# A change to a kernel

A Trainium2 kernel in Tile. Each change is traced through the code before it is run; then its result is given, and at the end why.

## The kernel

This version passes the check below. Parts that the changes do not touch are left out, as marked.

~~~python
from collections import deque
from contextlib import ExitStack
import concourse.bass as bass
import concourse.tile as tile
from concourse import mybir
from concourse._compat import with_exitstack
from concourse.masks import make_identity
F32 = mybir.dt.float32
I32 = mybir.dt.int32
U32 = mybir.dt.uint32
AF = mybir.ActivationFunctionType
ALU = mybir.AluOpType
AX = mybir.AxisListType
PSUM = bass.MemoryType.PSUM
DRAM = bass.MemoryType.DRAM
P = 128
S = 512
D = 1024
NH = 16
DH = 64
NE = 16
F = 512
NS = S // P
NC = D // P
NFC = F // P
LN_EPS = 1e-5
HEAD_EPS = 1e-6
NEG = -1e30
LOWEST = -3e38
LAST = 3
SLOTS = 5
@with_exitstack
def flamingo_layer(
    ctx: ExitStack,
    tc: tile.TileContext,
    x: bass.AP,
    ctx_in: bass.AP,
    g_xattn: bass.AP,
    g_ffn: bass.AP,
    wi: bass.AP,
    bi: bass.AP,
    wf: bass.AP,
    bf: bass.AP,
    ln_scale: bass.AP,
    router_w: bass.AP,
    gate_w: bass.AP,
    up_w: bass.AP,
    down_w: bass.AP,
    sh_gate_w: bass.AP,
    sh_up_w: bass.AP,
    sh_down_w: bass.AP,
    out: bass.AP,
):
    nc = tc.nc
    B = x.shape[0]
    T = B * S
    NT = T // P
    NJ = 2 * T // P + NE - 1
    out_rows = out.rearrange("b s d -> (b s) d")
    def bcast(ap: bass.AP, axis: int, n: int) -> bass.AP:
        ap = ap.unsqueeze(axis)
        shape = list(ap.shape)
        shape[axis] = n
        return ap.to_broadcast(shape)
    const = ctx.enter_context(tc.tile_pool(name="const", bufs=1))
    dram = ctx.enter_context(tc.tile_pool(name="dram", bufs=1, space=DRAM))
    ident = const.tile([P, P], F32, name="ident")
    make_identity(nc, ident)
    mhalf = const.tile([P, NH], F32, name="mhalf")
    nc.gpsimd.memset(mhalf, -0.5)
    gates_t = const.tile([P, 2], F32, name="gates_t")
    nc.sync.dma_start(gates_t[:, 0:1], g_xattn.unsqueeze(0).to_broadcast([P, 1]))
    nc.sync.dma_start(gates_t[:, 1:2], g_ffn.unsqueeze(0).to_broadcast([P, 1]))
    tg = const.tile([P, 2], F32, name="tg")
    nc.scalar.activation(tg, gates_t, AF.Tanh)
    tgx, tgf = tg[:, 0:1], tg[:, 1:2]
    logits = const.tile([P, NT, NE], F32, name="logits")
    mean2 = const.tile([P, NT], F32, name="mean2")
    rstd2 = const.tile([P, NT], F32, name="rstd2")
    x1_d = [dram.tile([P, D], F32, name=f"x1_d{i}") for i in range(NT)]
    base_d = [dram.tile([P, D], F32, name=f"base_d{i}") for i in range(NT)]
    yT_d = [dram.tile([P, NC * P], F32, name=f"yT_d{i}") for i in range(NT)]
    y_d = dram.tile([T, D], F32, name="y_d")
    nm_d = [dram.tile([NH, P], F32, name=f"nm_d{i}") for i in range(NT)]
    e_d = [dram.tile([NH, P], F32, name=f"e_d{i}") for i in range(NT)]
    routed_d = dram.tile([NJ * P, D], F32, name="routed_d")
    def inverse_deviation(pool, mv, eps: float, shape, out_ap=None):
        ve = pool.tile(shape, F32, tag="ve", name="ve")
        nc.gpsimd.tensor_scalar(ve, mv, eps, None, ALU.add)
        if out_ap is None:
            out_ap = pool.tile(shape, F32, tag="rstd", name="rstd")
        nc.gpsimd.tensor_tensor(out_ap, ve, mhalf[:, : shape[1]], ALU.pow)
        return out_ap
    def row_stats(pool, row):
        st = pool.tile([P, 2, 6], F32, tag="bst", name="bst")
        for k in range(2):
            nc.vector.bn_stats(st[:, k, :], row[:, k * 512 : (k + 1) * 512])
        mv = pool.tile([P, 2], F32, tag="bmv", name="bmv")
        nc.vector.bn_aggr(mv, st.rearrange("p a b -> p (a b)"))
        return mv
    ps = ctx.enter_context(tc.tile_pool(name="ps", bufs=2, space=PSUM))
    rs = ctx.enter_context(tc.tile_pool(name="rs", bufs=1))
    class Unit:
        def __init__(self, run, load=None):
            self.run, self.load = run, load
        def ready(self):
            if self.load is not None:
                self.load()
                self.load = None
    units: deque[Unit] = deque()
    def fill(n: int = 1):
        for _ in range(n):
            if not units:
                return
            unit = units.popleft()
            unit.ready()
            for k in range(min(2, len(units))):
                units[k].ready()
            unit.run()
    def shared_pair(pool, j: int, gate_up, down, store):
        st: dict = {}
        def load_y():
            st["yT"] = pool.tile([P, NC, 2 * P], F32, tag="yT2", name="yT2", bufs=2)
            for t in range(2):
                nc.sync.dma_start(
                    st["yT"][:, :, t * P : (t + 1) * P],
                    yT_d[2 * j + t].rearrange("p (c t) -> p c t", t=P),
                )
        def load_chunk(k: int):
            if k == 0:
                load_y()
            st[k] = gate_up(k)
        def chunk(k: int):
            if k == 0:
                st["hT"] = pool.tile([P, 2 * NFC, 2 * P], F32, tag="hT2", name="hT2", bufs=1)
            wg, wu = st.pop(k)
            pg = ps.tile([P, 2, 2 * P], F32, tag="g", name="pgu")
            for n, w in enumerate((wg, wu)):
                for c in range(NC):
                    nc.tensor.matmul(
                        pg[:, n, :], lhsT=w[:, c, :], rhs=st["yT"][:, c, :],
                        start=(c == 0), stop=(c == NC - 1),
                    )
            act = pool.tile([P, 2 * P], F32, tag="act", name="act", bufs=2)
            nc.scalar.activation(act, pg[:, 0, :], AF.Silu)
            nc.vector.tensor_mul(st["hT"][:, k, :], act, pg[:, 1, :])
        def load_row(t: int):
            st["row", t] = pool.tile([P, D], F32, tag="base", name="base", bufs=2)
            nc.sync.dma_start(st["row", t], x1_d[2 * j + t])
        def project_down(t: int, half: int):
            cols = slice(half * 512, (half + 1) * 512)
            po = ps.tile([P, 512], F32, tag="o", name="pso")
            for k in range(2 * NFC):
                nc.tensor.matmul(
                    po, lhsT=st["hT"][:, k, t * P : (t + 1) * P], rhs=down(k)[:, cols],
                    start=(k == 0), stop=(k == 2 * NFC - 1),
                )
            row = st["row", t]
            nc.vector.scalar_tensor_tensor(row[:, cols], po, tgf, row[:, cols], ALU.mult, ALU.add)
            if half == 1:
                store(2 * j + t, row)
        us = [Unit(lambda k=k: chunk(k), lambda k=k: load_chunk(k)) for k in range(2 * NFC)]
        for t in range(2):
            us.append(Unit(lambda t=t: project_down(t, 0), lambda t=t: load_row(t)))
            us.append(Unit(lambda t=t: project_down(t, 1)))
        return us
    early = ExitStack()
    sh = early.enter_context(tc.tile_pool(name="sh", bufs=1, side="right"))
    sh_down = sh.tile([P, 2 * NFC, D], F32, name="sh_down")
    def stream(k: int):
        cols = slice(k * P, (k + 1) * P)
        wg = sh.tile([P, NC, P], F32, tag="swg", name="swg", bufs=2)
        nc.sync.dma_start(wg, sh_gate_w[:, cols].rearrange("(c p) f -> p c f", p=P))
        wu = sh.tile([P, NC, P], F32, tag="swu", name="swu", bufs=2)
        nc.sync.dma_start(wu, sh_up_w[:, cols].rearrange("(c p) f -> p c f", p=P))
        return wg, wu
    def keep_base(i: int, row):
        nc.sync.dma_start(base_d[i], row)
    with ExitStack() as actx:
        ac = actx.enter_context(tc.tile_pool(name="ac", bufs=1))
        setup = ExitStack()
        su = setup.enter_context(tc.tile_pool(name="su", bufs=1))
        w3 = su.tile([P, 3 * NC, 48], F32, name="w3")
# ... lines 184 to 186 left out
        wgt = ac.tile([P, 2 * NC, 48], F32, name="wgt")
        nc.vector.tensor_copy(wgt[:, 0:NC, :], w3[:, 0:NC, :])
        nc.vector.tensor_add(wgt[:, NC:, :], w3[:, NC : 2 * NC, :], w3[:, 2 * NC :, :])
        bias_i = ac.tile([NH, 1], F32, name="bias_i")
        bias_f = ac.tile([NH, 1], F32, name="bias_f")
        nc.sync.dma_start(bias_i, bi.unsqueeze(1))
        nc.sync.dma_start(bias_f, bf.unsqueeze(1))
        ones = ac.tile([NH, P], F32, name="ones")
        nc.gpsimd.memset(ones, 1.0)
        lnsc = ac.tile([P, D], F32, name="lnsc")
        nc.sync.dma_start(lnsc, ln_scale.unsqueeze(0).to_broadcast([P, D]))
        nc.vector.tensor_scalar(lnsc, lnsc, tgx, None, ALU.mult)
        negmask = ac.tile([P, P], F32, name="negmask")
# ... lines 200 to 204 left out
        rw = su.tile([NE, D], F32, name="rw")
        nc.sync.dma_start(rw, router_w)
        rwT = ac.tile([P, NC, NE], F32, name="rwT")
        prw = ps.tile([P, NC, NE], F32, tag="tr", name="prw")
# ... lines 209 to 212 left out
        vs = [ac.tile([P, NH, DH + 1], F32, name=f"v{k}") for k in range(2)]
        for v in vs:
            nc.gpsimd.memset(v[:, :, DH : DH + 1], 1.0)
        state = ac.tile([P, NH // 2, 2 * (DH + 1)], F32, name="state")
        nc.gpsimd.memset(state, 0.0)
        wk = actx.enter_context(tc.tile_pool(name="wk", bufs=2))
        sm = actx.enter_context(tc.tile_pool(name="sm", bufs=3))
        gt = actx.enter_context(tc.tile_pool(name="gt", bufs=2))
        nc.sync.dma_start(sh_down, sh_down_w.rearrange("(c p) d -> p c d", p=P))
        def transposed(dst, src_of, copies):
            for half in range(2):
                pt = ps.tile([P, 4, P], F32, tag="tr", name="pt")
                for k in range(4):
                    nc.tensor.transpose(pt[:, k, :], src_of(half * 4 + k), ident)
                copies[half](dst[:, half * 4 : half * 4 + 4, :], pt)
# ... lines 228 to 230 left out
        def load(i: int):
            q = toks[i] = Tok()
            b, c = i // NS, i % NS
            q.x = wk.tile([P, D], F32, tag="x", name="x_sb", bufs=3)
            nc.sync.dma_start(q.x, x[b, c * P : (c + 1) * P, :])
            q.kv = wk.tile([P, D], F32, tag="kv", name="kv")
            nc.sync.dma_start(q.kv, ctx_in[b, c * P : (c + 1) * P, :])
        def normed(row, mean, rstd):
            o = wk.tile([P, D], F32, tag="row", name="row", bufs=2)
            nc.vector.tensor_scalar(o, row, mean, rstd, ALU.subtract, ALU.mult)
            return o
        def prep_norm(i: int):
            q = toks[i]
            mv = row_stats(sm, q.x)
            rstd = inverse_deviation(sm, mv[:, 1:2], LN_EPS, [P, 1])
            q.xn = normed(q.x, mv[:, 0:1], rstd)
            q.v = vs[i % 2]
            nc.gpsimd.tensor_copy(q.v[:, :, 0:DH], q.kv.rearrange("p (h d) -> p h d", d=DH))
        def prep_queries(i: int):
            q = toks[i]
            q.qT = wk.tile([P, NC, P], F32, tag="qT", name="qT")
            transposed(q.qT, lambda c: q.xn[:, c * P : (c + 1) * P], [nc.scalar.copy] * 2)
        def prep_keys(i: int):
            q = toks[i]
            q.kT = wk.tile([P, NC, P], F32, tag="kT", name="kT")
            transposed(q.kT, lambda c: q.kv[:, c * P : (c + 1) * P], [nc.vector.tensor_copy] * 2)
        def prep_gates(i: int):
            q, last, first = toks[i], i % NS == NS - 1, i % NS == 0
            pg = ps.tile([48, P], F32, tag="tr", name="pg")
# ... lines 260 to 265 left out
            def row(name, bufs=2):
                return gt.tile([NH, P], F32, tag=name, name=name, bufs=bufs)
# ... lines 268 to 297 left out
            q.d = wk.tile([P, NH, P], F32, tag="d", name="d")
            nc.sync.dma_start(q.d, nm_d[i].unsqueeze(0).to_broadcast([P, NH, P]))
            if not first:
# ... lines 301 to 303 left out
                q.eb = wk.tile([P, NC, P], F32, tag="eb", name="eb")
# ... lines 305 to 318 left out
        def prep_columns(i: int):
            q, last, first = toks[i], i % NS == NS - 1, i % NS == 0
            n = len(q.gates)
            pc = ps.tile([P, 3, NH], F32, tag="tr", name="pc")
            for k, g in enumerate(q.gates):
                nc.tensor.transpose(pc[:, k, :], g, ident[:NH, :NH])
            q.cols = sm.tile([P, 3, NH], F32, tag="cols", name="cols", bufs=2)
            nc.vector.tensor_copy(q.cols[:, 0:n, :], pc[:, 0:n, :])
            if not first:
                q.decay = sm.tile([P, NC], F32, tag="decay", name="decay", bufs=2)
# ... lines 329 to 332 left out
            if not last:
                q.wv = wk.tile([P, NH, DH + 1], F32, tag="wv", name="wv", bufs=1)
# ... lines 335 to 340 left out
        def scores(i: int, g: int):
            q = toks[i]
            banks = [ps.tile([P, 4, P], F32, tag="a", name="psc") for _ in range(2)]
# ... lines 344 to 354 left out
        def values(i: int, g: int):
            q, first = toks[i], i % NS == 0
            if g == 0:
                q.u = wk.tile([P, NH, DH + 1], F32, tag="u", name="u_sb", bufs=1)
            pav = ps.tile([P, 4, DH + 1], F32, tag="o", name="pav")
# ... lines 360 to 373 left out
        def grow(i: int, g: int):
# ... lines 375 to 380 left out
            pst = ps.tile([P, 2, 2 * E1], F32, tag="o", name="pst")
# ... lines 382 to 395 left out
        def head_norm(i: int):
            q = toks[i]
            nrm = sm.tile([P, NH], F32, tag="nrm", name="nrm")
# ... lines 399 to 405 left out
            tot = sm.tile([P, NH], F32, tag="tot", name="tot")
            nc.vector.reduce_sum(tot, hv, AX.X)
            nc.vector.scalar_tensor_tensor(hv, bcast(tot, 2, DH), -1.0 / DH, hv, ALU.mult, ALU.add)
            sq = wk.tile([P, NH, DH], F32, tag="sq", name="sq", bufs=1)
            nc.scalar.activation(sq, hv, AF.Square)
            var = sm.tile([P, NH], F32, tag="var", name="var")
            nc.vector.reduce_sum(var, sq, AX.X)
            nc.gpsimd.tensor_scalar(var, var, 1.0 / DH, HEAD_EPS, ALU.mult, ALU.add)
            rstd = sm.tile([P, NH], F32, tag="hrstd", name="hrstd")
# ... lines 415 to 418 left out
            nc.gpsimd.tensor_tensor(xs, xs, hv, ALU.add)
        def finish_rows(i: int):
            q = toks[i]
            nc.sync.dma_start(x1_d[i], q.x)
            mv = row_stats(sm, q.x)
            rstd = inverse_deviation(sm, mv[:, 1:2], LN_EPS, [P, 1])
            q.y = normed(q.x, mv[:, 0:1], rstd)
            nc.sync.dma_start(y_d[i * P : (i + 1) * P, :], q.y)
        def finish_route(i: int):
            q = toks[i]
            yT = wk.tile([P, NC, P], F32, tag="yT", name="yT", bufs=1)
            transposed(
                yT, lambda c: q.y[:, c * P : (c + 1) * P], [nc.scalar.copy, nc.vector.tensor_copy]
            )
            nc.sync.dma_start(yT_d[i], yT.rearrange("p c t -> p (c t)"))
            pl = ps.tile([P, NE], F32, tag="tr", name="pl")
            for c in range(NC):
                nc.tensor.matmul(
                    pl, lhsT=yT[:, c, :], rhs=rwT[:, c, :], start=(c == 0), stop=(c == NC - 1)
                )
            nc.vector.tensor_copy(logits[:, i, :], pl)
            if i % 2 == 1 and i // 2 < NT // 2 - LAST:
                units.extend(shared_pair(sh, i // 2, stream, lambda k: sh_down[:, k, :], keep_base))
# ... lines 442 to 448 left out
        for i in range(NT):
            nxt, last = i + 1 < NT, i % NS == NS - 1
            if nxt:
                prep_norm(i + 1)
# ... lines 453 to 484 left out
    wts = ctx.enter_context(tc.tile_pool(name="wts", bufs=2))
    loaded = []
    def weights(gate: bass.AP, up: bass.AP):
        wg = wts.tile([P, NC, F], F32, tag="wg", name="wg")
        wu = wts.tile([P, NC, F], F32, tag="wu", name="wu")
        nc.sync.dma_start(wg, gate)
        loaded.append(nc.sync.dma_start(wu, up).ins)
        return wg, wu
    slot_i = rs.tile([P, 2, NT], I32, name="slot_i")
    wtop = rs.tile([P, 2, NT], F32, name="wtop")
    tok_i = rs.tile([P, NJ], I32, name="tok_i")
    exp_i = rs.tile([1, NJ], I32, name="exp_i")
    def routing():
        with tc.tile_pool(name="rt", bufs=1, side="right") as rt:
            _routing(rt)
    def _routing(rt):
        def big(name, tag=None):
            return rt.tile([P, NT, NE], F32, tag=tag or name, name=name)
        def iota(name, n, base, step, mult):
            t = rt.tile([P, n], I32, tag="iota_i", name=name + "_i")
            nc.gpsimd.iota(t, pattern=[[step, n]], base=base, channel_multiplier=mult)
            o = rt.tile([P, n], F32, name=name)
            nc.gpsimd.tensor_copy(o, t)
            return o
        col_e = iota("col_e", NE, 0, 1, 0)
        col_p = iota("col_p", P, 0, 1, 0)
        col_j = iota("col_j", NJ, 0, 1, 0)
        col_full = iota("col_full", NT, 0, P, 0)
        tokid = iota("tokid", NT, 0, P, 1)
        ones_p = rt.tile([P, P], F32, name="ones_p")
        nc.gpsimd.memset(ones_p, 1.0)
        before = rt.tile([P, P], F32, name="before")
        nc.gpsimd.affine_select(
            out=before, in_=ones_p, compare_op=ALU.is_gt, fill=0.0, base=0,
            pattern=[[1, P]], channel_multiplier=-1,
        )
        ones_l = rt.tile([P, max(NT, NE)], F32, name="ones_l")
        nc.gpsimd.memset(ones_l, 1.0)
        prob = big("prob")
        red = rt.tile([P, NT], F32, name="red")
        nc.vector.reduce_max(red, logits, AX.X)
# ... lines 526 to 530 left out
        top = rt.tile([P, NT, 8], F32, name="top")
        top_at = rt.tile([P, NT, 8], U32, name="top_at")
# ... lines 533 to 535 left out
        at = rt.tile([P, 2, NT], F32, name="at")
# ... lines 537 to 550 left out
        pin = ps.tile([P, NT, NE], F32, tag="tr", name="pin")
        nc.tensor.matmul(pin.rearrange("p i e -> p (i e)"), lhsT=before, rhs=both.rearrange("p i e -> p (i e)"), start=True, stop=True)
        ptot = ps.tile([P, NT, NE], F32, tag="tr", name="ptot")
        nc.tensor.matmul(ptot.rearrange("p i e -> p (i e)"), lhsT=ones_p, rhs=both.rearrange("p i e -> p (i e)"), start=True, stop=True)
        tots = rt.tile([P, NE, NT], F32, name="tots")
        nc.vector.tensor_copy(tots, ptot.rearrange("p i e -> p e i"))
        upto = rt.tile([P, NE, NT], F32, name="upto")
        for e in range(NE):
            nc.vector.tensor_tensor_scan(upto[:, e, :], ones_l[:, :NT], tots[:, e, :], 0.0, ALU.mult, ALU.add)
        full = rt.tile([P, NE, NT], F32, tag="full", name="full")
        count = upto[:, :, NT - 1 : NT].rearrange("p e o -> p (e o)")
        nc.vector.tensor_tensor(full, bcast(count, 2, NT), bcast(col_full, 1, NE), ALU.is_gt)
        ntile = rt.tile([P, NE], F32, name="ntile")
        nc.vector.reduce_sum(ntile, full, AX.X)
        end = rt.tile([P, NE], F32, name="end")
        nc.vector.tensor_tensor_scan(end, ones_l[:, :NE], ntile, 0.0, ALU.mult, ALU.add)
        start = rt.tile([P, NE], F32, name="start")
        nc.vector.tensor_sub(start, end, ntile)
        nc.vector.tensor_scalar(start, start, float(P), None, ALU.mult)
        nc.vector.tensor_sub(upto, upto, tots)
        nc.vector.tensor_tensor(upto, upto, bcast(start, 2, NT), ALU.add)
        pos = big("pos")
        nc.vector.tensor_tensor(pos, pin, upto.rearrange("p e i -> p i e"), ALU.add)
        slot = rt.tile([P, 2, NT], F32, name="slot")
        for k in range(2):
            nc.vector.tensor_mul(hot[k], hot[k], pos)
            nc.vector.reduce_sum(slot[:, k, :], hot[k], AX.X)
        nc.vector.tensor_copy(slot_i, slot)
        past = rt.tile([1, NJ, NE], F32, name="past")
        nc.vector.tensor_tensor(past, bcast(end[0:1, :], 1, NJ), bcast(col_j[0:1, :], 2, NE), ALU.is_le)
        expert = rt.tile([1, NJ], F32, name="expert")
        nc.vector.reduce_sum(expert, past, AX.X)
        nc.vector.tensor_scalar(expert, expert, float(NE - 1), None, ALU.min)
        nc.vector.tensor_copy(exp_i, expert)
        hi_i = rt.tile([P, 2, NT], I32, name="hi_i")
        lo_i = rt.tile([P, 2, NT], I32, name="lo_i")
        nc.vector.tensor_scalar(hi_i, slot_i, 7, None, ALU.arith_shift_right)
        nc.vector.tensor_scalar(lo_i, slot_i, P - 1, None, ALU.bitwise_and)
        hi = rt.tile([P, 2, NT], F32, name="hi")
        lo = rt.tile([P, 2, NT], F32, name="lo")
        nc.vector.tensor_copy(hi, hi_i)
        nc.vector.tensor_copy(lo, lo_i)
        ptok = ps.tile([P, NJ], F32, tag="tr", name="ptok")
        for n in range(2 * NT):
            k, i = n // NT, n % NT
            place = rt.tile([P, P], F32, tag="place", name="place", bufs=3)
            nc.vector.tensor_scalar(place, col_p, lo[:, k, i : i + 1], None, ALU.is_equal)
            which = rt.tile([P, NJ], F32, tag="which", name="which", bufs=3)
            nc.vector.tensor_scalar(
                which, col_j, hi[:, k, i : i + 1], tokid[:, i : i + 1], ALU.is_equal, ALU.mult
            )
            nc.tensor.matmul(ptok, lhsT=place, rhs=which, start=(n == 0), stop=(n == 2 * NT - 1))
        nc.vector.tensor_copy(tok_i, ptok)
    routing()
    fill(len(units))
    early.close()
    mv_ = ctx.enter_context(tc.tile_pool(name="moe", bufs=2))
    wtd = ctx.enter_context(tc.tile_pool(name="wtd", bufs=2))
    def weights_down(down: bass.AP):
        wd = wtd.tile([P, NFC, D], F32, tag="wd", name="wd")
        loaded.append(nc.sync.dma_start(wd, down).ins)
        return wd
    def rows_transposed(row):
        xT = mv_.tile([P, NC, P], F32, tag="xT", name="xT")
        for half in range(2):
            pt = ps.tile([P, 4, P], F32, tag="tr", name="ptx")
            for k in range(4):
                c = half * 4 + k
                nc.tensor.transpose(pt[:, k, :], row[:, c * P : (c + 1) * P], ident)
            nc.scalar.copy(xT[:, half * 4 : half * 4 + 4, :], pt)
        return xT
    def hidden(xT, wg, wu):
        pg = ps.tile([P, F], F32, tag="g", name="pgate")
        pu = ps.tile([P, F], F32, tag="a", name="pup")
        for c in range(NC):
            nc.tensor.matmul(pg, lhsT=xT[:, c, :], rhs=wg[:, c, :], start=(c == 0), stop=(c == NC - 1))
            nc.tensor.matmul(pu, lhsT=xT[:, c, :], rhs=wu[:, c, :], start=(c == 0), stop=(c == NC - 1))
        hid = mv_.tile([P, F], F32, tag="hid", name="hid", bufs=2)
        nc.scalar.activation(hid, pg, AF.Silu)
        nc.vector.tensor_mul(hid, hid, pu)
        return hid
    def project(hid, wd, out):
        pt = ps.tile([P, NFC, P], F32, tag="tr", name="pth")
        for c in range(NFC):
            nc.tensor.transpose(pt[:, c, :], hid[:, c * P : (c + 1) * P], ident)
        hT = mv_.tile([P, NFC, P], F32, tag="hT", name="hT")
        nc.vector.tensor_copy(hT, pt)
        for half in range(2):
            cols = slice(half * 512, (half + 1) * 512)
            po = ps.tile([P, 512], F32, tag="o", name="po")
            for c in range(NFC):
                nc.tensor.matmul(
                    po, lhsT=hT[:, c, :], rhs=wd[:, c, cols], start=(c == 0), stop=(c == NFC - 1)
                )
            out(half, cols, po)
    def expert_of(j: int):
        with tc.issue_after(loaded[-1]):
            return nc.sync.value_load(exp_i[0:1, j : j + 1], min_val=0, max_val=NE - 1)
    def expert_weights(j: int):
        if loaded:
            e = bass.ds(expert_of(j), 1)
        else:
            e = bass.ds(nc.sync.value_load(exp_i[0:1, j : j + 1], min_val=0, max_val=NE - 1), 1)
        return weights(
            gate_w[e].rearrange("o (c p) f -> p (o c) f", p=P),
            up_w[e].rearrange("o (c p) f -> p (o c) f", p=P),
        )
    def expert_down(j: int):
        return weights_down(down_w[bass.ds(expert_of(j), 1)].rearrange("o (c p) d -> p (o c) d", p=P))
    def gathered(src, index):
        t = mv_.tile([P, D], F32, tag="gat", name="gat", bufs=4)
        nc.gpsimd.indirect_dma_start(
            out=t, out_offset=None, in_=src[:], in_offset=bass.IndirectOffsetOnAxis(ap=index, axis=0)
        )
        return t
    gat = {j: gathered(y_d, tok_i[:, j : j + 1]) for j in range(2)}
    wgu = {j: expert_weights(j) for j in range(2)}
    wdn = {0: expert_down(0)}
    xTs = {0: rows_transposed(gat.pop(0))}
    hids = {}
    for j in range(NJ + 1):
        if j + 2 < NJ:
            gat[j + 2] = gathered(y_d, tok_i[:, j + 2 : j + 3])
        if j + 1 < NJ:
            xTs[j + 1] = rows_transposed(gat.pop(j + 1))
        if j < NJ:
            hids[j] = hidden(xTs.pop(j), *wgu.pop(j))
        if j >= 1:
            yo = mv_.tile([P, D], F32, tag="yo", name="yo")
            def evict(half, cols, po, yo=yo):
                (nc.scalar.copy if half == 0 else nc.vector.tensor_copy)(yo[:, cols], po)
            project(hids.pop(j - 1), wdn.pop(j - 1), evict)
            nc.scalar.dma_start(routed_d[(j - 1) * P : j * P, :], yo)
        if j + 2 < NJ:
            wgu[j + 2] = expert_weights(j + 2)
        if 1 <= j + 1 < NJ:
            wdn[j + 1] = expert_down(j + 1)
    def combine(i: int, row=None):
        if row is None:
            row = mv_.tile([P, D], F32, tag="sum", name="sum", bufs=3)
            nc.sync.dma_start(row, base_d[i])
        for k in range(2):
            r = gathered(routed_d, slot_i[:, k, i : i + 1])
            nc.vector.scalar_tensor_tensor(row, r, wtop[:, k, i : i + 1], row, ALU.mult, ALU.add)
        nc.scalar.dma_start(out_rows[i * P : (i + 1) * P, :], row)
    halves = []
    for k in range(2):
        cols = slice(k * F, (k + 1) * F)
        wg, wu = weights(
            sh_gate_w[:, cols].rearrange("(c p) f -> p c f", p=P),
            sh_up_w[:, cols].rearrange("(c p) f -> p c f", p=P),
        )
        halves.append((wg, wu, weights_down(sh_down_w[cols, :].rearrange("(c p) d -> p c d", p=P))))
    def held(k: int):
        wg, wu, _ = halves[k // NFC]
        cols = slice(k % NFC * P, (k % NFC + 1) * P)
        return wg[:, :, cols], wu[:, :, cols]
    for j in range(NT // 2 - LAST, NT // 2):
        units.extend(shared_pair(mv_, j, held, lambda k: halves[k // NFC][2][:, k % NFC, :], combine))
    todo = deque(range(NT - 2 * LAST))
    n = len(units)
    while units:
        fill()
        while todo and len(todo) > len(units) * (NT - 2 * LAST) // n:
            combine(todo.popleft())
_INS = [
    "x", "ctx_2048", "g_xattn", "g_ffn",
# ... lines 718 to 721 left out
def kernel(**inputs):
# ... lines 723 to 729 left out
    for name in _INS:
        a = _np.ascontiguousarray(inputs[name])
        arrays[f"in_{name}_dram"] = a
        args.append(
            nc.dram_tensor(f"in_{name}_dram", a.shape, _mybir.dt.from_np(a.dtype), kind="ExternalInput").ap()
        )
    shape = inputs["x"].shape
    args.append(nc.dram_tensor("out_0_dram", shape, _mybir.dt.float32, kind="ExternalOutput").ap())
# ... lines 738 to 742 left out
~~~

## The check

Each version is built for the chip and then run in the instruction-level simulator with its race detector on. The run must end, and the outputs must be finite and agree with the reference within bounds. A version can fail by a data race, a semaphore race, a deadlock, NaN or inf, wrong values, a read of memory that it has not written, or a refusal by the build. The simulator fills memory that was never written with NaN and refuses most reads of bytes that still belong to an earlier tile. Tile gives a tile its slot at its first write; tiles of one tag take their slots in the order in which the code first writes them, while other ready work may be reordered; a deadlock over slots is found when the kernel is built.

## Change 1, to the kernel above

~~~diff
--- before.py
+++ after.py
@@ -27,6 +27,9 @@
 HEAD_EPS = 1e-6
 NEG = -1e30
 LOWEST = -3e38
+CAP = 576
+TILES = -(-CAP // P)
+WIDE = 512
 LAST = 3
 SLOTS = 5
 @with_exitstack
@@ -55,7 +58,8 @@
     B = x.shape[0]
     T = B * S
     NT = T // P
-    NJ = 2 * T // P + NE - 1
+    NOV = (2 * T - 2 * CAP) // P + 2
+    NJ = NE * TILES + NOV
     out_rows = out.rearrange("b s d -> (b s) d")
     def bcast(ap: bass.AP, axis: int, n: int) -> bass.AP:
         ap = ap.unsqueeze(axis)
@@ -83,7 +87,7 @@
     y_d = dram.tile([T, D], F32, name="y_d")
     nm_d = [dram.tile([NH, P], F32, name=f"nm_d{i}") for i in range(NT)]
     e_d = [dram.tile([NH, P], F32, name=f"e_d{i}") for i in range(NT)]
-    routed_d = dram.tile([NJ * P, D], F32, name="routed_d")
+    routed_d = dram.tile([2 * T + NJ * P, D], F32, name="routed_d")
     def inverse_deviation(pool, mv, eps: float, shape, out_ap=None):
         ve = pool.tile(shape, F32, tag="ve", name="ve")
         nc.gpsimd.tensor_scalar(ve, mv, eps, None, ALU.add)
@@ -117,10 +121,10 @@
             for k in range(min(2, len(units))):
                 units[k].ready()
             unit.run()
-    def shared_pair(pool, j: int, gate_up, down, store):
+    def shared_pair(pool, tags, j: int, gate_up, down, store):
         st: dict = {}
         def load_y():
-            st["yT"] = pool.tile([P, NC, 2 * P], F32, tag="yT2", name="yT2", bufs=2)
+            st["yT"] = pool.tile([P, NC, 2 * P], F32, tag=tags[0], name="yT2", bufs=2)
             for t in range(2):
                 nc.sync.dma_start(
                     st["yT"][:, :, t * P : (t + 1) * P],
@@ -132,7 +136,7 @@
             st[k] = gate_up(k)
         def chunk(k: int):
             if k == 0:
-                st["hT"] = pool.tile([P, 2 * NFC, 2 * P], F32, tag="hT2", name="hT2", bufs=1)
+                st["hT"] = pool.tile([P, 2 * NFC, 2 * P], F32, tag=tags[1], name="hT2", bufs=tags[3])
             wg, wu = st.pop(k)
             pg = ps.tile([P, 2, 2 * P], F32, tag="g", name="pgu")
             for n, w in enumerate((wg, wu)):
@@ -145,7 +149,7 @@
             nc.scalar.activation(act, pg[:, 0, :], AF.Silu)
             nc.vector.tensor_mul(st["hT"][:, k, :], act, pg[:, 1, :])
         def load_row(t: int):
-            st["row", t] = pool.tile([P, D], F32, tag="base", name="base", bufs=2)
+            st["row", t] = pool.tile([P, D], F32, tag=tags[2], name="base", bufs=2 + (tags[2] == "yo"))
             nc.sync.dma_start(st["row", t], x1_d[2 * j + t])
         def project_down(t: int, half: int):
             cols = slice(half * 512, (half + 1) * 512)
@@ -438,7 +442,7 @@
                 )
             nc.vector.tensor_copy(logits[:, i, :], pl)
             if i % 2 == 1 and i // 2 < NT // 2 - LAST:
-                units.extend(shared_pair(sh, i // 2, stream, lambda k: sh_down[:, k, :], keep_base))
+                units.extend(shared_pair(sh, ("yT2", "hT2", "base", 1), i // 2, stream, lambda k: sh_down[:, k, :], keep_base))
         load(0)
         prep_norm(0)
         prep_queries(0)
@@ -483,17 +487,23 @@
         fill()
         finish_route(NT - 1)
     wts = ctx.enter_context(tc.tile_pool(name="wts", bufs=2))
-    loaded = []
     def weights(gate: bass.AP, up: bass.AP):
         wg = wts.tile([P, NC, F], F32, tag="wg", name="wg")
         wu = wts.tile([P, NC, F], F32, tag="wu", name="wu")
         nc.sync.dma_start(wg, gate)
-        loaded.append(nc.sync.dma_start(wu, up).ins)
+        nc.sync.dma_start(wu, up)
         return wg, wu
-    slot_i = rs.tile([P, 2, NT], I32, name="slot_i")
+    def expert_weights(e: int):
+        return weights(
+            gate_w[e].rearrange("(c p) f -> p c f", p=P), up_w[e].rearrange("(c p) f -> p c f", p=P)
+        )
+    wgu = {e: expert_weights(e) for e in range(2)}
     wtop = rs.tile([P, 2, NT], F32, name="wtop")
     tok_i = rs.tile([P, NJ], I32, name="tok_i")
-    exp_i = rs.tile([1, NJ], I32, name="exp_i")
+    row_i = rs.tile([P, NJ], I32, name="row_i")
+    exp_i = rs.tile([1, NOV], I32, name="exp_i")
+    nov_i = rs.tile([1, 1], I32, name="nov_i")
+    wide_i = rs.tile([1, NE], I32, name="wide_i")
     def routing():
         with tc.tile_pool(name="rt", bufs=1, side="right") as rt:
             _routing(rt)
@@ -509,7 +519,9 @@
         col_e = iota("col_e", NE, 0, 1, 0)
         col_p = iota("col_p", P, 0, 1, 0)
         col_j = iota("col_j", NJ, 0, 1, 0)
+        col_own = iota("col_own", NE, 0, TILES * P, 0)
         col_full = iota("col_full", NT, 0, P, 0)
+        spare = iota("spare", NJ, 2 * T, P, 1)
         tokid = iota("tokid", NT, 0, P, 1)
         ones_p = rt.tile([P, P], F32, name="ones_p")
         nc.gpsimd.memset(ones_p, 1.0)
@@ -557,29 +569,40 @@
         upto = rt.tile([P, NE, NT], F32, name="upto")
         for e in range(NE):
             nc.vector.tensor_tensor_scan(upto[:, e, :], ones_l[:, :NT], tots[:, e, :], 0.0, ALU.mult, ALU.add)
+        count = upto[:, :, NT - 1 : NT].rearrange("p e o -> p (e o)")
+        wide = rt.tile([1, NE], F32, name="wide")
+        nc.vector.tensor_scalar(wide, count[0:1, :], float(WIDE), None, ALU.is_gt)
+        nc.vector.tensor_copy(wide_i, wide)
+        past = rt.tile([P, NE], F32, name="past")
+        nc.vector.tensor_scalar(past, count, -float(CAP), None, ALU.add)
         full = rt.tile([P, NE, NT], F32, tag="full", name="full")
-        count = upto[:, :, NT - 1 : NT].rearrange("p e o -> p (e o)")
-        nc.vector.tensor_tensor(full, bcast(count, 2, NT), bcast(col_full, 1, NE), ALU.is_gt)
+        nc.vector.tensor_tensor(full, bcast(past, 2, NT), bcast(col_full, 1, NE), ALU.is_gt)
         ntile = rt.tile([P, NE], F32, name="ntile")
         nc.vector.reduce_sum(ntile, full, AX.X)
         end = rt.tile([P, NE], F32, name="end")
         nc.vector.tensor_tensor_scan(end, ones_l[:, :NE], ntile, 0.0, ALU.mult, ALU.add)
-        start = rt.tile([P, NE], F32, name="start")
-        nc.vector.tensor_sub(start, end, ntile)
-        nc.vector.tensor_scalar(start, start, float(P), None, ALU.mult)
+        nc.vector.tensor_copy(nov_i, end[0:1, NE - 1 : NE])
+        shift = rt.tile([P, NE], F32, name="shift")
+        nc.vector.tensor_sub(shift, end, ntile)
+        nc.vector.tensor_scalar(shift, shift, float(P), float(NE * TILES * P - CAP), ALU.mult, ALU.add)
+        nc.vector.tensor_sub(shift, shift, col_own)
         nc.vector.tensor_sub(upto, upto, tots)
-        nc.vector.tensor_tensor(upto, upto, bcast(start, 2, NT), ALU.add)
         pos = big("pos")
         nc.vector.tensor_tensor(pos, pin, upto.rearrange("p e i -> p i e"), ALU.add)
+        over = big("over")
+        nc.vector.scalar_tensor_tensor(over, pos, float(CAP), bcast(shift, 1, NT), ALU.is_ge, ALU.mult)
+        nc.vector.tensor_add(pos, pos, over)
+        nc.vector.tensor_tensor(pos, pos, bcast(col_own, 1, NT), ALU.add)
         slot = rt.tile([P, 2, NT], F32, name="slot")
+        slot_i = rt.tile([P, 2, NT], I32, name="slot_i")
         for k in range(2):
             nc.vector.tensor_mul(hot[k], hot[k], pos)
             nc.vector.reduce_sum(slot[:, k, :], hot[k], AX.X)
         nc.vector.tensor_copy(slot_i, slot)
-        past = rt.tile([1, NJ, NE], F32, name="past")
-        nc.vector.tensor_tensor(past, bcast(end[0:1, :], 1, NJ), bcast(col_j[0:1, :], 2, NE), ALU.is_le)
-        expert = rt.tile([1, NJ], F32, name="expert")
-        nc.vector.reduce_sum(expert, past, AX.X)
+        done = rt.tile([1, NOV, NE], F32, name="done")
+        nc.vector.tensor_tensor(done, bcast(end[0:1, :], 1, NOV), bcast(col_j[0:1, :NOV], 2, NE), ALU.is_le)
+        expert = rt.tile([1, NOV], F32, name="expert")
+        nc.vector.reduce_sum(expert, done, AX.X)
         nc.vector.tensor_scalar(expert, expert, float(NE - 1), None, ALU.min)
         nc.vector.tensor_copy(exp_i, expert)
         hi_i = rt.tile([P, 2, NT], I32, name="hi_i")
@@ -590,6 +613,9 @@
         lo = rt.tile([P, 2, NT], F32, name="lo")
         nc.vector.tensor_copy(hi, hi_i)
         nc.vector.tensor_copy(lo, lo_i)
+        rowid = rt.tile([P, 2, NT], F32, name="rowid")
+        for k in range(2):
+            nc.vector.tensor_scalar(rowid[:, k, :], tokid, float(k * T + 1), None, ALU.add)
         ptok = ps.tile([P, NJ], F32, tag="tr", name="ptok")
         for n in range(2 * NT):
             k, i = n // NT, n % NT
@@ -597,10 +623,20 @@
             nc.vector.tensor_scalar(place, col_p, lo[:, k, i : i + 1], None, ALU.is_equal)
             which = rt.tile([P, NJ], F32, tag="which", name="which", bufs=3)
             nc.vector.tensor_scalar(
-                which, col_j, hi[:, k, i : i + 1], tokid[:, i : i + 1], ALU.is_equal, ALU.mult
+                which, col_j, hi[:, k, i : i + 1], rowid[:, k, i : i + 1], ALU.is_equal, ALU.mult
             )
             nc.tensor.matmul(ptok, lhsT=place, rhs=which, start=(n == 0), stop=(n == 2 * NT - 1))
-        nc.vector.tensor_copy(tok_i, ptok)
+        none = rt.tile([P, NJ], F32, name="none")
+        nc.vector.tensor_scalar(none, ptok, 0.0, None, ALU.is_equal)
+        dest = rt.tile([P, NJ], F32, name="dest")
+        nc.vector.scalar_tensor_tensor(dest, ptok, -1.0, none, ALU.add, ALU.add)
+        second = rt.tile([P, NJ], F32, name="second")
+        nc.vector.tensor_scalar(second, dest, float(T), -float(T), ALU.is_ge, ALU.mult)
+        nc.vector.tensor_add(second, second, dest)
+        nc.vector.tensor_copy(tok_i, second)
+        nc.vector.tensor_mul(none, none, spare)
+        nc.vector.tensor_add(dest, dest, none)
+        nc.vector.tensor_copy(row_i, dest)
     routing()
     fill(len(units))
     early.close()
@@ -608,89 +644,172 @@
     wtd = ctx.enter_context(tc.tile_pool(name="wtd", bufs=2))
     def weights_down(down: bass.AP):
         wd = wtd.tile([P, NFC, D], F32, tag="wd", name="wd")
-        loaded.append(nc.sync.dma_start(wd, down).ins)
+        nc.sync.dma_start(wd, down)
         return wd
-    def rows_transposed(row):
-        xT = mv_.tile([P, NC, P], F32, tag="xT", name="xT")
+    def expert_down(e: int):
+        return weights_down(down_w[e].rearrange("(c p) d -> p c d", p=P))
+    def gathered(src, index):
+        t = mv_.tile([P, D], F32, tag="gat", name="gat", bufs=6)
+        nc.gpsimd.indirect_dma_start(
+            out=t[: index.shape[0], :], out_offset=None, in_=src[:],
+            in_offset=bass.IndirectOffsetOnAxis(ap=index, axis=0),
+        )
+        return t
+    def scattered(index, row):
+        nc.gpsimd.indirect_dma_start(
+            out=routed_d[:], out_offset=bass.IndirectOffsetOnAxis(ap=index, axis=0),
+            in_=row, in_offset=None,
+        )
+    def widths(k: int):
+        return min(P, CAP - k * P)
+    gat = {}
+    xTs = {}
+    def gather(e: int, k: int):
+        if e < NE:
+            j = e * TILES + k
+            gat[e, k] = gathered(y_d, tok_i[: widths(k), j : j + 1])
+    def transpose_rows(e: int, k: int):
+        if e == NE:
+            return
+        if k == 0:
+            xTs[e] = mv_.tile([P, NC, CAP], F32, tag="xT", name="xT")
+        row, n = gat.pop((e, k)), widths(k)
         for half in range(2):
             pt = ps.tile([P, 4, P], F32, tag="tr", name="ptx")
-            for k in range(4):
-                c = half * 4 + k
-                nc.tensor.transpose(pt[:, k, :], row[:, c * P : (c + 1) * P], ident)
-            nc.scalar.copy(xT[:, half * 4 : half * 4 + 4, :], pt)
-        return xT
-    def hidden(xT, wg, wu):
-        pg = ps.tile([P, F], F32, tag="g", name="pgate")
-        pu = ps.tile([P, F], F32, tag="a", name="pup")
-        for c in range(NC):
-            nc.tensor.matmul(pg, lhsT=xT[:, c, :], rhs=wg[:, c, :], start=(c == 0), stop=(c == NC - 1))
-            nc.tensor.matmul(pu, lhsT=xT[:, c, :], rhs=wu[:, c, :], start=(c == 0), stop=(c == NC - 1))
-        hid = mv_.tile([P, F], F32, tag="hid", name="hid", bufs=2)
-        nc.scalar.activation(hid, pg, AF.Silu)
-        nc.vector.tensor_mul(hid, hid, pu)
-        return hid
-    def project(hid, wd, out):
-        pt = ps.tile([P, NFC, P], F32, tag="tr", name="pth")
-        for c in range(NFC):
-            nc.tensor.transpose(pt[:, c, :], hid[:, c * P : (c + 1) * P], ident)
-        hT = mv_.tile([P, NFC, P], F32, tag="hT", name="hT")
-        nc.vector.tensor_copy(hT, pt)
-        for half in range(2):
-            cols = slice(half * 512, (half + 1) * 512)
-            po = ps.tile([P, 512], F32, tag="o", name="po")
-            for c in range(NFC):
-                nc.tensor.matmul(
-                    po, lhsT=hT[:, c, :], rhs=wd[:, c, cols], start=(c == 0), stop=(c == NFC - 1)
-                )
-            out(half, cols, po)
-    def expert_of(j: int):
-        with tc.issue_after(loaded[-1]):
-            return nc.sync.value_load(exp_i[0:1, j : j + 1], min_val=0, max_val=NE - 1)
-    def expert_weights(j: int):
-        if loaded:
-            e = bass.ds(expert_of(j), 1)
-        else:
-            e = bass.ds(nc.sync.value_load(exp_i[0:1, j : j + 1], min_val=0, max_val=NE - 1), 1)
-        return weights(
-            gate_w[e].rearrange("o (c p) f -> p (o c) f", p=P),
-            up_w[e].rearrange("o (c p) f -> p (o c) f", p=P),
-        )
-    def expert_down(j: int):
-        return weights_down(down_w[bass.ds(expert_of(j), 1)].rearrange("o (c p) d -> p (o c) d", p=P))
-    def gathered(src, index):
-        t = mv_.tile([P, D], F32, tag="gat", name="gat", bufs=4)
-        nc.gpsimd.indirect_dma_start(
-            out=t, out_offset=None, in_=src[:], in_offset=bass.IndirectOffsetOnAxis(ap=index, axis=0)
-        )
-        return t
-    gat = {j: gathered(y_d, tok_i[:, j : j + 1]) for j in range(2)}
-    wgu = {j: expert_weights(j) for j in range(2)}
+            for c4 in range(4):
+                c = half * 4 + c4
+                nc.tensor.transpose(pt[:, c4, :n], row[:n, c * P : (c + 1) * P], ident[:n, :n])
+            (nc.scalar.copy if half == 0 else nc.vector.tensor_copy)(
+                xTs[e][:, half * 4 : half * 4 + 4, k * P : k * P + n], pt[:, :, :n]
+            )
+        gather(e + 1, k)
+    def where_wide(flag):
+        for arm in tc.Switch({mybir.EngineType.PE: flag}, 2):
+            if arm == 1:
+                yield
+    def expert(e: int):
+        (wg, wu), xT = wgu.pop(e), xTs[e]
+        hT = mv_.tile([P, NFC, CAP], F32, tag="hT", name="hT")
+        rest = ps.tile([P, 2, NFC, CAP - WIDE], F32, tag="o", name="prest")
+        nc.vector.memset(rest, 0.0)
+        for k in range(NFC):
+            fs = slice(k * P, (k + 1) * P)
+            pg = ps.tile([P, WIDE], F32, tag="g", name="pgate")
+            pu = ps.tile([P, WIDE], F32, tag="a", name="pup")
+            for w, po in ((wg, pg), (wu, pu)):
+                for c in range(NC):
+                    nc.tensor.matmul(po, lhsT=w[:, c, fs], rhs=xT[:, c, :WIDE], start=(c == 0), stop=(c == NC - 1))
+            act = mv_.tile([P, WIDE], F32, tag="act", name="act")
+            nc.scalar.activation(act, pg, AF.Silu)
+            nc.vector.tensor_mul(hT[:, k, :WIDE], act, pu)
+            transpose_rows(e + 1, k)
+        flag = nc.tensor.value_load(wide_i[0:1, e : e + 1], min_val=0, max_val=1)
+        for _ in where_wide(flag):
+            for k in range(NFC):
+                fs = slice(k * P, (k + 1) * P)
+                for n, w in enumerate((wg, wu)):
+                    for c in range(NC):
+                        nc.tensor.matmul(
+                            rest[:, n, k, :], lhsT=w[:, c, fs], rhs=xT[:, c, WIDE:],
+                            start=(c == 0), stop=(c == NC - 1),
+                        )
+        act = mv_.tile([P, WIDE], F32, tag="act", name="act")
+        act = act[:, : NFC * (CAP - WIDE)].rearrange("p (k t) -> p k t", k=NFC)
+        nc.scalar.activation(act, rest[:, 0, :, :], AF.Silu)
+        nc.vector.tensor_mul(hT[:, :, WIDE:], act, rest[:, 1, :, :])
+        transpose_rows(e + 1, TILES - 1)
+        xTs.pop(e)
+        last = [ps.tile([P, 512], F32, tag=tag, name="po") for tag in "ga"]
+        for po in last:
+            nc.vector.memset(po, 0.0)
+        wd = wdn.pop(e)
+        for k in range(TILES):
+            n = widths(k)
+            yo = mv_.tile([P, D], F32, tag="yo", name="yo", bufs=3)
+            pos = [ps.tile([P, 512], F32, tag="o", name="po") for _ in range(2)] if n == P else last
+            def product(half):
+                cols = slice(half * 512, (half + 1) * 512)
+                for c in range(NFC):
+                    nc.tensor.matmul(
+                        pos[half][:n, :], lhsT=hT[:, c, k * P : k * P + n], rhs=wd[:, c, cols],
+                        start=(c == 0), stop=(c == NFC - 1),
+                    )
+            if n == P:
+                product(0)
+                product(1)
+            else:
+                for _ in where_wide(flag):
+                    product(0)
+                    product(1)
+            nc.scalar.copy(yo[:n, :512], pos[0][:n, :])
+            nc.vector.tensor_copy(yo[:n, 512:], pos[1][:n, :])
+            j = e * TILES + k
+            scattered(row_i[:n, j : j + 1], yo[:n, :])
+    for k in range(TILES):
+        gather(0, k)
     wdn = {0: expert_down(0)}
-    xTs = {0: rows_transposed(gat.pop(0))}
-    hids = {}
-    for j in range(NJ + 1):
-        if j + 2 < NJ:
-            gat[j + 2] = gathered(y_d, tok_i[:, j + 2 : j + 3])
-        if j + 1 < NJ:
-            xTs[j + 1] = rows_transposed(gat.pop(j + 1))
-        if j < NJ:
-            hids[j] = hidden(xTs.pop(j), *wgu.pop(j))
-        if j >= 1:
-            yo = mv_.tile([P, D], F32, tag="yo", name="yo")
-            def evict(half, cols, po, yo=yo):
-                (nc.scalar.copy if half == 0 else nc.vector.tensor_copy)(yo[:, cols], po)
-            project(hids.pop(j - 1), wdn.pop(j - 1), evict)
-            nc.scalar.dma_start(routed_d[(j - 1) * P : j * P, :], yo)
-        if j + 2 < NJ:
-            wgu[j + 2] = expert_weights(j + 2)
-        if 1 <= j + 1 < NJ:
-            wdn[j + 1] = expert_down(j + 1)
+    for k in range(TILES):
+        transpose_rows(0, k)
+    for e in range(NE):
+        if e + 1 < NE:
+            wdn[e + 1] = expert_down(e + 1)
+        expert(e)
+        if e + 2 < NE:
+            wgu[e + 2] = expert_weights(e + 2)
+    nov = nc.values_load(nov_i[0:1, 0:1], min_val=0, max_val=NOV)
+    with tc.If(nov > 0):
+        tok_d = dram.tile([NOV, P], I32, name="tok_d")
+        row_d = dram.tile([NOV, P], I32, name="row_d")
+        exp_d = dram.tile([NOV, 1], I32, name="exp_d")
+        nc.sync.dma_start(tok_d.rearrange("t p -> p t"), tok_i[:, NE * TILES :])
+        nc.sync.dma_start(row_d.rearrange("t p -> p t"), row_i[:, NE * TILES :])
+        nc.sync.dma_start(exp_d.rearrange("t o -> o t"), exp_i)
+        with tc.For_i(0, nov, 1) as i:
+            one = bass.ds(i, 1)
+            tok = mv_.tile([P, 1], I32, tag="tok", name="tok", bufs=1)
+            nc.sync.dma_start(tok, tok_d[one].rearrange("o p -> p o"))
+            to = mv_.tile([P, 1], I32, tag="to", name="to", bufs=1)
+            nc.sync.dma_start(to, row_d[one].rearrange("o p -> p o"))
+            ex = mv_.tile([1, 1], I32, tag="ex", name="ex", bufs=1)
+            nc.sync.dma_start(ex, exp_d[one])
+            e = bass.ds(nc.sync.value_load(ex, min_val=0, max_val=NE - 1), 1)
+            wg, wu = weights(
+                gate_w[e].rearrange("o (c p) f -> p (o c) f", p=P),
+                up_w[e].rearrange("o (c p) f -> p (o c) f", p=P),
+            )
+            wd = weights_down(down_w[e].rearrange("o (c p) d -> p (o c) d", p=P))
+            row = gathered(y_d, tok)
+            xT = mv_.tile([P, NC, CAP], F32, tag="xT", name="xT")
+            for half in range(2):
+                pt = ps.tile([P, 4, P], F32, tag="tr", name="ptx")
+                for c in range(4):
+                    nc.tensor.transpose(pt[:, c, :], row[:, (half * 4 + c) * P : (half * 4 + c + 1) * P], ident)
+                nc.scalar.copy(xT[:, half * 4 : half * 4 + 4, :P], pt)
+            hT = mv_.tile([P, NFC, CAP], F32, tag="hT", name="hT")
+            for k in range(NFC):
+                fs = slice(k * P, (k + 1) * P)
+                pgu = [ps.tile([P, P], F32, tag=tag, name="pgu") for tag in "ga"]
+                for w, po in zip((wg, wu), pgu):
+                    for c in range(NC):
+                        nc.tensor.matmul(po, lhsT=w[:, c, fs], rhs=xT[:, c, :P], start=(c == 0), stop=(c == NC - 1))
+                act = mv_.tile([P, WIDE], F32, tag="act", name="act")
+                nc.scalar.activation(act[:, :P], pgu[0], AF.Silu)
+                nc.vector.tensor_mul(hT[:, k, :P], act[:, :P], pgu[1])
+            yo = mv_.tile([P, D], F32, tag="yo", name="yo", bufs=3)
+            for half in range(2):
+                cols = slice(half * 512, (half + 1) * 512)
+                po = ps.tile([P, 512], F32, tag="o", name="po")
+                for c in range(NFC):
+                    nc.tensor.matmul(po, lhsT=hT[:, c, :P], rhs=wd[:, c, cols], start=(c == 0), stop=(c == NFC - 1))
+                nc.vector.tensor_copy(yo[:, cols], po)
+            scattered(to, yo)
     def combine(i: int, row=None):
         if row is None:
-            row = mv_.tile([P, D], F32, tag="sum", name="sum", bufs=3)
+            row = mv_.tile([P, D], F32, tag="gat", name="sum", bufs=6)
             nc.sync.dma_start(row, base_d[i])
         for k in range(2):
-            r = gathered(routed_d, slot_i[:, k, i : i + 1])
+            r = mv_.tile([P, D], F32, tag="gat", name="gat", bufs=6)
+            nc.sync.dma_start(r, routed_d[k * T + i * P : k * T + (i + 1) * P, :])
             nc.vector.scalar_tensor_tensor(row, r, wtop[:, k, i : i + 1], row, ALU.mult, ALU.add)
         nc.scalar.dma_start(out_rows[i * P : (i + 1) * P, :], row)
     halves = []
@@ -706,7 +825,7 @@
         cols = slice(k % NFC * P, (k % NFC + 1) * P)
         return wg[:, :, cols], wu[:, :, cols]
     for j in range(NT // 2 - LAST, NT // 2):
-        units.extend(shared_pair(mv_, j, held, lambda k: halves[k // NFC][2][:, k % NFC, :], combine))
+        units.extend(shared_pair(mv_, ("xT", "hT", "yo", 2), j, held, lambda k: halves[k // NFC][2][:, k % NFC, :], combine))
     todo = deque(range(NT - 2 * LAST))
     n = len(units)
     while units:
~~~

### Trace

1. Hunks, in order.
- Constants: `CAP` 576, `TILES` 5, `WIDE` 512.
- `NOV` is new, `NJ = 80 + NOV`, and `routed_d` grows to `2T + NJ*P` rows.
- `shared_pair` takes tags and bufs for `yT`, `hT` and `row`; the early call keeps the old ones.
- `weights` drops `loaded`; experts 0 and 1 load into `wg`/`wu` before routing; `row_i`, `nov_i`, `wide_i` are new.
- Routing: `col_own`, `spare`, `wide`, `past`, `shift`, `over`, `done`, `rowid`, `none`, `dest`, `second`.
- Expert phase: static experts, `gat` 6 slots, partial gathers, scatters, PSUM tiles `rest` (tag o) and `last` (g, a), `tc.Switch` on PE.
- Overflow: `tc.If` and `tc.For_i`, with `tok_d`, `row_d`, `exp_d`.
- `combine` reads `routed_d` directly; late pairs use tags xT, hT, yo.

2. Sizes. B is not printed. `pin` of `[P, NT, NE]` is one matmul output, so NT ≤ 32. With NT = 32: T = 4096, NOV = 7040/128 + 2 = 57, NJ = 137, and `ptok` has 137 columns, inside a bank. The lines making `hot`, `both` and `wtop` in `_routing` are left out.

3. Do slots collide? After `tensor_sub(upto, upto, tots)`, `pos` is the rank inside the expert. `count` is a view of `upto`, but `wide` and `past` read it before that subtraction.
- Expert 3, rank 100: slot 1920 + 100 = 2020, hi 15, lo 100, so j = 3·5 + 0.
- Rank 575: slot 2495, hi 19, lo 63, inside `widths(4)` = 64.
- Rank 576 with first overflow tile s: `pos + shift + col_own` = 576 + 128s + 10240 − 576, so hi = 80 + s, lo = 0.
Every pair has its own slot.

4. Can overflow exceed NOV? With m overflowing experts the tiles number at most (8192 − 576m)/128 + m. One expert holds at most T pairs, giving 28 tiles; m = 2 gives at most 57; larger m gives fewer. `full` counts up to 32 tiles per expert. `max_val=NOV` holds.

5. Index decode. Token 7 with k = 1: `rowid` 4104, `dest` 4103, `second` 7. Empty place: `ptok` 0, `none` 1, `dest` 0, `tok_i` 0, then `dest` becomes `spare` = 2T + 128j + p, below `2T + NJ*P`. Destinations are unique within each scatter, which the Trainium skill, "DMA: Bandwidth & Descriptors", requires of an indirect scatter. Each of these vector ops has at most one PSUM input. Rows 0..2T−1, which `combine` reads, are each written by exactly one scatter.

6. Is a pair lost when the arm is skipped? `wide` is `count > 512`. Ranks 512..575 exist only then. With flag 0, `rest` and `last` hold the memset zeros: `act` = Silu(0), `hT[:, :, WIDE:]` = 0, `yo[:64]` = 0, and all 64 destinations are spare rows. Nothing unwritten is read, because `nc.vector.memset(rest, 0.0)` and `nc.vector.memset(po, 0.0)` stand outside the arms.

7. `rest` is 2·4·64·4 = 2048 bytes, one bank holding eight groups. The Trainium skill, "PSUM — Partial Sum Buffer", says a starting matmul clears the written-bits of the bank but not the data. The loops finish c = 0..7 of one (n, k) before the next start, so no two groups are open together. ScalarE reads `rest[:, 0]`; the vector read of `rest[:, 1]` needs `act` and follows it.

8. Partial tile, n = 64. The gather writes `t[:64]`, the transposes read `row[:64]` with `ident[:64, :64]` and write `pt[:, c4, :64]`, and the copy reads `pt[:, :, :n]` only. `xT` columns 512..575 of expert e+1 come from `transpose_rows(e + 1, TILES - 1)`, traced before `expert(e + 1)`. `yo[:64]` is copied and scattered; its lower rows stay untouched.

9. PSUM slots: tags g, a, o, tr at two slots each make eight banks, unchanged.
- o: `rest` is last read by the `hT[:, :, WIDE:]` multiply, traced before the first `pos` pair. The next `rest` waits for a `pos` of k = 3, which is earlier code.
- g, a: `last` takes one slot of each after `pg`/`pu` of k = 2 are read, and the down loop asks for no other g or a tile. `last` is released by the k = 4 copies.
No wait points forward.

10. SBUF slots.
- `gat`: five gathers fill slots 1–5, `gather(1, 0)` takes slot 6, and `gather(1, 1)` takes the slot of (0, 0), already transposed. For e = 15, `transpose_rows(16, k)` returns at once and `gather(16, k)` is guarded.
- `xT`: `xTs[2]` is first written in `expert(1)`; `xTs[0]` is last read in the first switch of `expert(0)`.
- `wd`: `wdn[e + 1]` needs the slot of e−1, which is finished. `wgu[e + 2]` is traced after `expert(e)`.
- Late phase: bufs agree per tag (xT 2, hT 2, yo 3, act 2, gat 6), and `combine` holds at most three `gat` tiles.

11. Space per partition in the expert phase: `wts` 64 KiB, `wtd` 32, `gat` 24, `xT` 2·18 = 36, `hT` 2·9 = 18, `act` 4, `yo` 12, total 190 KiB. `const` and `rs` add about 5 KiB. About 195 KiB stands against about 208 usable, a margin above 10 KiB.

12. Removed waits. `issue_after` ordered the sync value loads only; the static phase has none left. The sixteen `nc.tensor.value_load` flags read `wide_i`, written in routing. The old order from the `routed_d` stores to the gathers becomes an order from scatters naming `routed_d[:]` to reads of its slices, which overlap as tile accesses.

13. Overflow loop. Trip 0 reads column 80 of `tok_i`/`row_i` through `tok_d[0]`; the last trip, nov − 1 ≤ 56, is in range. `exp_i[i]` counts the experts whose `end` ≤ i, which names the owner of tile i. Only `:P` columns of `xT`, `hT` and `act` are written and read. The stores into `tok_d.rearrange("t p -> p t")` have a last step of 128 elements: 128·57 = 7296 single-element descriptors over 16 engines, 456 each, far under the limit of 65,535 on the DMA page. That page calls the pattern one descriptor per element and does not forbid it.

14. Open points. How `tc.Switch` on PE alone keeps PE's semaphore counts equal in an empty arm, and whether sixteen flag registers fit, the Trainium skill does not say. Whether the build accepts the strided stores of step 13 is equally not shown. These steps stay open and carry no finding.

15. Weighing. No printed line gives a certain fault: indices, slots, banks and space all close. The remaining risks, in the order they would be met, are a build refusal (strided stores, switch, registers), then a race or hang around the arms. The riskiest new access is the read of `rest` and `last` after a skipped arm, closed by the two memsets outside the arms. The version is expected to pass.

Verdict before the run: it passes the check (chance of passing: 60 in 100).

### Result

The version passed the check. It also gave the right result on a Trainium2 chip.

## Why change 1 passed

A near version read memory that it had not written, or went out of bounds:

~~~text
RuntimeError: Attempt to read data for psum tensor prest_12667 (id: 856) accessed memory that's potentially conflicting with
  - po_12475 (line 705, id: 837)
  - po_12489 (line 705, id: 839)
~~~

From that version to this one (the hunks that bear on the fault; 12 others are left out):

~~~diff
--- before.py
+++ after.py
@@ -671,4 +691,6 @@
         (wg, wu), xT = wgu.pop(e), xTs[e]
         hT = mv_.tile([P, NFC, CAP], F32, tag="hT", name="hT")
+        rest = ps.tile([P, 2, NFC, CAP - WIDE], F32, tag="o", name="prest")
+        nc.vector.memset(rest, 0.0)
         for k in range(NFC):
             fs = slice(k * P, (k + 1) * P)
@@ -683,5 +705,4 @@
             transpose_rows(e + 1, k)
         flag = nc.tensor.value_load(wide_i[0:1, e : e + 1], min_val=0, max_val=1)
-        rest = ps.tile([P, 2, NFC, CAP - WIDE], F32, tag="o", name="prest")
         for _ in where_wide(flag):
             for k in range(NFC):
@@ -699,9 +720,12 @@
         transpose_rows(e + 1, TILES - 1)
         xTs.pop(e)
+        last = [ps.tile([P, 512], F32, tag=tag, name="po") for tag in "ga"]
+        for po in last:
+            nc.vector.memset(po, 0.0)
         wd = wdn.pop(e)
         for k in range(TILES):
             n = widths(k)
             yo = mv_.tile([P, D], F32, tag="yo", name="yo", bufs=3)
-            pos = [ps.tile([P, 512], F32, tag="o", name="po") for _ in range(2)]
+            pos = [ps.tile([P, 512], F32, tag="o", name="po") for _ in range(2)] if n == P else last
             def product(half):
                 cols = slice(half * 512, (half + 1) * 512)
~~~

The riskiest place is a PSUM tile that only a `tc.Switch` arm fills. `rest` is read by `nc.scalar.activation(act, rest[:, 0, :, :], AF.Silu)` for every expert, but its matmuls run only under `where_wide(flag)`, when an expert has more than 512 pairs. In the near version `rest` had no other writer. With the arm skipped, its tag `o` slot still held earlier `po` tiles, and the message names that: `prest_12667` read against `po_12475` and `po_12489`, both from line 705, which is the near version's `pos = [...]` line. The rule comes from the check and the message: most reads of bytes that still belong to an earlier tile are refused, this one among them.

Here `nc.vector.memset(rest, 0.0)` stands outside the arm, so every path writes the 2·4·64·4 = 2048 bytes first. The 64-row down tile likely had the same exposure in the near version (not run, the `rest` read stopped it); it now uses `last`, cleared by `nc.vector.memset(po, 0.0)`. When the arm runs, each group opens with `start=(c == 0)`; by the Trainium skill, "PSUM — Partial Sum Buffer", that clears the bank's written-bits but keeps the data of finished groups. When it is skipped, the zero rows scatter to `spare` rows at or above `2 * T`, which `combine` never reads. In the near version those stale rows likely went unread on a chip (not run).

The trace in hindsight. Step 6 decided it: it named the two memsets outside the arms, and step 15 ranked that read as the riskiest. The count in step 13 holds: by the Trainium skill, "DMA: Bandwidth & Descriptors", the engine count is the largest number up to 16 that divides the slowest dim of both sides, and after `rearrange("t p -> p t")` that dim is the 128 of `p` on both, so 16 engines take 456 each, plus one for the semaphore. Step 2 assumed NT = 32, as B is not printed; steps 3 to 5 rest on the left-out `hot` and `both`. The result settles step 14 for the inputs run: the switch, the flag loads and the strided stores built, and the kernel ran. Whether `nov > 0` occurred is not shown.

To carry over. When a change puts a tile's writer inside a conditional arm and leaves its reader outside, follow the skipped path and find an unconditional write of every byte read, such as a memset before the arm. Then check that the placeholder values land only in rows nothing reads.
